# A change to a kernel

A Trainium2 kernel in Tile. Each change is traced through the code before it is run; then its result is given, and at the end why.

## The inputs

From the reference program:

~~~python
kernel_name = 'mk_adaln_ffn_d1_seqx_r4_6cd185'
~~~

The reference program's inputs, by name, type and shape:

~~~text
x: float32 [64, 64, 1024]
itok_B_0_15: int32 [64]
L0_cond_weights: float32 [16, 64, 64]
L0_ffn_qweight: int32 [1024, 768]
L0_ffn_weight_scale: float32 [1024, 1]
L0_ffn_weight_zero_point: float32 [1024, 1]
L0_ffn_bias: float32 [1024]
~~~

## The kernel

This version passes the check below.

~~~python
from contextlib import ExitStack
import concourse.bass as bass
import concourse.tile as tile
from concourse import mybir
from concourse.bass import ds, ts
from concourse._compat import with_exitstack
F32 = mybir.dt.float32
F16 = mybir.dt.float16
BF = mybir.dt.bfloat16
I32 = mybir.dt.int32
U16 = mybir.dt.uint16
AF = mybir.ActivationFunctionType
ALU = mybir.AluOpType
AX = mybir.AxisListType
QUNIT = 2.0**-24
SUMS = 2.0**-13
LARGEST = 4.0
LEAST = 2.0**-100
EXPONENT = 0x7F800000
@with_exitstack
def adaln_ffn(ctx: ExitStack, tc: tile.TileContext, x, cond, cw, qw, ws, wz, bias, out):
    nc = tc.nc
    B, C, T = x.shape
    _, NK, D = cw.shape
    N = qw.shape[2]
    P = 128
    NP = B // 2
    NG = NP // 2
    KT = T // P
    LO, HI = slice(0, C), slice(C, P)
    WARM = 43
    xf = x.rearrange("(i j) c t -> (j c) i t", j=2)
    of = out.rearrange("(i j) c t -> (j c) i t", j=2)
    const = ctx.enter_context(tc.tile_pool(name="const", bufs=1))
    xp = ctx.enter_context(tc.tile_pool(name="xp", bufs=8))
    ap = ctx.enter_context(tc.tile_pool(name="ap", bufs=2))
    hp = ctx.enter_context(tc.tile_pool(name="hp", bufs=2))
    sp = ctx.enter_context(tc.tile_pool(name="sp", bufs=4))
    unpacking = ExitStack()
    qp = unpacking.enter_context(tc.tile_pool(name="qp", bufs=3))
    ps_s = ctx.enter_context(tc.tile_pool(name="ps_s", bufs=2, space=bass.MemoryType.PSUM))
    ps_o = [ctx.enter_context(tc.tile_pool(name="ps_a", bufs=1, space=bass.MemoryType.PSUM))]
    ctx.enter_context(tc.manual_schedule())
    ctx.enter_context(nc.allow_low_precision("bounds of magnitudes alone"))
    xts = {}
    def load_pair(p, ts_=slice(0, T)):
        g, i = divmod(p, 2)
        if g not in xts:
            xts[g] = xp.tile([P, 2, T], F32, name="xt")
        nc.sync.dma_start(xts[g][:, i, ts_], xf[:, p, ts_])
    def load_x(g):
        xts[g] = xp.tile([P, 2, T], F32, name="xt")
        nc.sync.dma_start(xts[g], xf[:, 2 * g : 2 * g + 2, :])
    NW = qw.shape[1] // P
    qr = qp.tile([P, NW, N], U16, name="qr", bufs=1)
    qv = qw.rearrange("h (w p) n -> h p w n", p=P)
    def load_q(w, n=1):
        nc.sync.dma_start(qr[:, w : w + n, :], qv[0, :, w : w + n, :])
    w32 = const.tile([P, NK, D], F32, name="w32")
    cb = const.tile([NK, B], I32, name="cb")
    zsb = const.tile([P, N], F32, name="zsb")
    zsc = const.tile([P, N], F32, name="zsc")
    scb = const.tile([P, N], F32, name="scb")
    bib = const.tile([P, N], F32, name="bib")
    nc.scalar.dma_start(cb, cond.partition_broadcast(NK))
    nc.sync.dma_start(w32, cw)
    load_pair(0, slice(0, T // 2))
    load_pair(0, slice(T // 2, T))
    load_pair(1)
    load_q(0)
    load_q(1)
    load_q(2, 2)
    load_q(4, 2)
    load_pair(2)
    load_pair(3)
    nc.sync.dma_start(scb, ws.rearrange("n o -> (n o)").partition_broadcast(P))
    nc.sync.dma_start(zsb, wz.rearrange("n o -> (n o)").partition_broadcast(P))
    load_x(2)
    dummy = const.tile([P, P], BF, name="dummy")
    nc.vector.memset(dummy, 1.0)
    one = const.tile([P, 2], F32, name="one")
    nc.vector.memset(one, 0.0)
    nc.scalar.activation(one, one, AF.Copy, bias=1.0)
    wbd = const.tile([P, 2, P], F32, name="wbd")
    nc.gpsimd.memset(wbd, 0.0)
    ones = const.tile([P, P], BF, name="ones")
    nc.gpsimd.memset(ones, 0.0)
    for h in (LO, HI):
        nc.gpsimd.memset(ones[h, h], SUMS)
    all_ones = const.tile([P, P], BF, name="all_ones")
    nc.gpsimd.memset(all_ones, SUMS)
    half = const.tile([P, 2], F32, name="half")
    nc.gpsimd.memset(half, 0.0)
    for j, h in enumerate((LO, HI)):
        nc.gpsimd.memset(half[h, j : j + 1], 1.0)
    spread = const.tile([NK, P], BF, name="spread")
    nc.gpsimd.memset(spread, LARGEST)
    kio_i = const.tile([NK, 1], I32, name="kio_i")
    nc.gpsimd.iota(kio_i, pattern=[[0, 1]], base=0, channel_multiplier=1)
    kio = const.tile([NK, 1], F32, name="kio")
    nc.vector.tensor_copy(kio, kio_i)
    off = const.tile([P, P], I32, name="off")
    nc.gpsimd.iota(off, pattern=[[1, P]], base=0, channel_multiplier=-1)
    eye = const.tile([P, P], BF, name="eye")
    nc.vector.tensor_scalar(eye, off, 0, None, ALU.is_equal)
    def powers(sums, up, down, least=True):
        if least:
            nc.vector.tensor_scalar(sums, sums, LEAST, None, ALU.max)
        nc.vector.tensor_scalar(
            down.bitcast(I32), sums.bitcast(I32), EXPONENT, EXPONENT, ALU.bitwise_and, ALU.bitwise_xor
        )
        nc.vector.tensor_scalar(up.bitcast(I32), sums.bitcast(I32), EXPONENT, None, ALU.bitwise_and)
    q16 = const.tile([P, KT, N], U16, name="q16")
    qT = q16.bitcast(F16)
    def unpack(kt, n=1):
        w = kt if kt < 2 else kt - 2
        to, of_ = q16[:, kt : kt + n, :], qr[:, w : w + n, :]
        if kt in (2, 3):
            nc.vector.tensor_scalar(to, of_, 6, 63, ALU.logical_shift_right, ALU.bitwise_and)
        else:
            nc.vector.tensor_scalar(to, of_, 63, None, ALU.bitwise_and)
    tab = const.tile([P, NK, 2, D], F16, name="tab")
    wup = const.tile([P, NK], F32, name="wup")
    wupb = const.tile([P, NP], F32, name="wupb")
    wdn = const.tile([P, NK], F32, name="wdn")
    wsc = qp.tile([P, NK, D], F32, name="wsc", bufs=1)
    wmx = const.tile([P, NK], BF, name="wmx")
    tmp = {}
    def weights_largest():
        nc.vector.tensor_reduce(wmx, w32, AX.X, ALU.max, apply_absolute_value=True)
    def weights_turn():
        pt = ps_s.tile([NK, P], F32, name="pt", tag="s")
        nc.tensor.matmul(pt, lhsT=wmx, rhs=eye, start=True, stop=True)
        tmp["pt"] = pt
    def weights_diagonal():
        most = const.tile([NK, 1], F32, name="most")
        nc.vector.tensor_reduce(most, tmp["pt"], AX.X, ALU.max)
        diag = const.tile([NK, NK], BF, name="diag")
        nc.vector.tensor_scalar(diag, eye[0:NK, 0:NK], most[:, 0:1], None, ALU.mult)
        tmp["diag"] = diag
    def weights_bounds():
        pw = ps_s.tile([P, NK], F32, name="pw", tag="s")
        nc.tensor.matmul(pw, lhsT=spread, rhs=tmp["diag"], start=True, stop=True)
        tmp["pw"] = pw
    def weights_powers():
        powers(tmp["pw"], wup, wdn)
    def weights_scaled():
        nc.vector.tensor_tensor(wsc, w32, wdn.unsqueeze(2).to_broadcast([P, NK, D]), ALU.mult)
    def weights_high():
        nc.scalar.copy(tab[:, :, 0, :], wsc)
    def weights_low():
        nc.vector.tensor_tensor(tab[:, :, 1, :], wsc, tab[:, :, 0, :], ALU.subtract)
    def weights_hot():
        hot = const.tile([NK, B], BF, name="hot")
        nc.vector.tensor_scalar(hot, cb, kio[:, 0:1], None, ALU.is_equal)
        up_k = const.tile([NK, NK], F32, name="up_k")
        nc.vector.tensor_tensor(up_k, wup[0:NK, :], eye[0:NK, 0:NK], ALU.mult)
        up_1 = const.tile([NK, 1], F32, name="up_1")
        nc.vector.tensor_reduce(up_1, up_k, AX.X, ALU.add)
        up_w = const.tile([NK, P], BF, name="up_w")
        nc.vector.tensor_scalar(up_w, spread, up_1[:, 0:1], None, ALU.mult)
        tmp["hot"] = up_w, hot
    def weights_of_batches():
        up_w, hot = tmp["hot"]
        pb_ = ps_s.tile([P, B], F32, name="pb_", tag="s")
        nc.tensor.matmul(pb_, lhsT=up_w, rhs=hot, start=True, stop=True)
        for j, h in enumerate((LO, HI)):
            nc.vector.tensor_scalar(
                wupb[h], pb_.rearrange("p (i j) -> p i j", j=2)[h, :, j], 1.0 / LARGEST, None, ALU.mult
            )
    wsts = {}
    conditions = {}
    def conditions_of(p):
        conditions[p] = [
            nc.sync.value_load(cb[0:1, 2 * p + j : 2 * p + j + 1], min_val=0, max_val=NK - 1) for j in range(2)
        ]
    def select_pair(p):
        g, i = divmod(p, 2)
        if i == 0:
            wsts[g] = sp.tile([P, 2, 2, 2, D], F16, name="wst")
        if p not in conditions:
            conditions_of(p)
        for j, k in enumerate(conditions[p]):
            nc.sync.dma_start(wsts[g][:, i, :, j, :], tab[:, ds(k, 1), :, :].rearrange("p o a d -> p (o a) d"))
    def select(g):
        for p in (2 * g, 2 * g + 1):
            select_pair(p)
    st = {}
    BOTH = slice(0, 2)
    def magnitudes(g, i):
        if g not in st:
            st[g] = {
                "l1": sp.tile([P, 2], BF, name="l1"),
                "u": sp.tile([P, 2], F32, name="u"),
                "hs": sp.tile([P, 2], F32, name="hs"),
                "xs": sp.tile([P, 2], F32, name="xs"),
                "up": sp.tile([P, 2], F32, name="up"),
                "down": sp.tile([P, 2], F32, name="down"),
                "hf": ap.tile([P, 2, T], F16, name="hf"),
                "lf": ap.tile([P, 2, T], F16, name="lf"),
                "xa": ap.tile([P, 2, 2, T], F16, name="xa"),
            }
        junk = ap.tile([P, T], BF, name="junk", bufs=1)
        nc.scalar.activation(junk, xts[g][:, i, :], AF.Abs, accum_out=st[g]["l1"][:, i : i + 1])
    def bounds(g, sl=BOTH):
        pl = ps_s.tile([P, 2], F32, name="pl", tag="s")
        nc.tensor.matmul(pl[:, sl], lhsT=ones, rhs=st[g]["l1"][:, sl], start=True, stop=True)
        st[g]["pl"] = pl
    def scales(g, sl=BOTH):
        powers(st[g]["pl"][:, sl], st[g]["up"][:, sl], st[g]["down"][:, sl])
    def unscales(g):
        nc.vector.scalar_tensor_tensor(st[g]["u"], st[g]["up"], 0.25 / QUNIT, wupb[:, 2 * g : 2 * g + 2], ALU.mult, ALU.mult)
    def scales_in_full(g):
        pl = st[g]["pl"]
        powers(pl, pl, st[g]["down"])
        nc.vector.scalar_tensor_tensor(st[g]["u"], pl, 0.25 / QUNIT, wupb[:, 2 * g : 2 * g + 2], ALU.mult, ALU.mult)
    ALL = slice(0, T)
    HALVES = [slice(0, T // 2), slice(T // 2, T)]
    def split_1(g, i, ts_=ALL, sums=None):
        nc.scalar.activation(
            st[g]["hf"][:, i, ts_],
            xts[g][:, i, ts_],
            AF.Copy,
            scale=st[g]["down"][:, i : i + 1],
            accum_out=st[g]["xs"][:, i : i + 1] if sums is None else sums,
        )
    def split_2(g, i, ts_=ALL):
        nc.vector.scalar_tensor_tensor(
            st[g]["lf"][:, i, ts_],
            xts[g][:, i, ts_],
            st[g]["down"][:, i : i + 1],
            st[g]["hf"][:, i, ts_],
            ALU.mult,
            ALU.subtract,
        )
    def stack_high(g, sl=BOTH, ts_=ALL):
        hf, xa = st[g]["hf"], st[g]["xa"]
        nc.sync.dma_start(xa[LO, sl, 0, ts_], hf[LO, sl, ts_])
        nc.sync.dma_start(xa[HI, sl, 1, ts_], hf[HI, sl, ts_])
    def stack_low(g, sl=BOTH, ts_=ALL):
        lf, xa = st[g]["lf"], st[g]["xa"]
        nc.sync.dma_start(xa[HI, sl, 0, ts_], lf[LO, sl, ts_])
        nc.sync.dma_start(xa[LO, sl, 1, ts_], lf[HI, sl, ts_])
    def split_sums(g):
        xs = st[g]["xs"]
        xh = sp.tile([P, 2, 2], F16, name="xh")
        for j, (h, o) in enumerate(((LO, HI), (HI, LO))):
            nc.scalar.copy(xh[h, :, j], xs[h, :])
            for i in range(2):
                s = slice(i, i + 1)
                nc.scalar.activation(xh[o, s, j], xh[h, s, j], AF.Identity, bias=xs[h, s], scale=-1.0)
        st[g]["xh"] = xh
    def feature_sums(g):
        xh = st[g]["xh"]
        pu = ps_s.tile([P, 2, 2], F32, name="pu", tag="s")
        for i in range(2):
            for a in range(2):
                nc.tensor.matmul(
                    pu[:, i, :],
                    lhsT=wsts[g][:, i, a].rearrange("p j d -> p (j d)"),
                    rhs=xh[:, i, :],
                    start=(a == 0),
                    stop=(a == 1),
                )
        st[g]["pu"] = pu
    def unscale_sums(g):
        for j, h in enumerate((LO, HI)):
            nc.vector.scalar_tensor_tensor(
                st[g]["hs"][h, :], st[g]["pu"][h, :, j], QUNIT, st[g]["u"][h, :], ALU.mult, ALU.mult
            )
    xm = {}
    wm = const.tile([P, 2, 2], F32, name="wm")
    pb = const.tile([P, 2, 2, 2], BF, name="pb")
    st[0] = {n: const.tile([P, 2], F32, name=n + "0") for n in ("xs", "u", "hs")}
    updown = const.tile([P, 2, 2, 2], F32, name="updown")
    def early_select(p):
        for j, h in enumerate((LO, HI)):
            k = nc.gpsimd.value_load(cb[0:1, 2 * p + j : 2 * p + j + 1], min_val=0, max_val=NK - 1)
            nc.gpsimd.tensor_copy(wbd[h, p, h], w32[h, ds(k, 1), :].rearrange("p o d -> p (o d)"))
    def early_weights(p):
        wl = const.tile([P, 1], F32, name=f"wl{p}")
        nc.vector.tensor_reduce(wl, wbd[:, p, :], AX.X, ALU.max, apply_absolute_value=True)
        nc.vector.tensor_scalar(wm[:, p, :], half, wl[:, 0:1], None, ALU.mult)
    def early_sums(p):
        junk = ap.tile([P, T], BF, name="junk", bufs=1)
        nc.scalar.activation(junk, xts[0][:, p, :], AF.Copy, accum_out=st[0]["xs"][:, p : p + 1])
    def early_magnitudes(p, n, ts_, eng):
        xm[p, n] = const.tile([P, 1], F32, name=f"xm{p}{n}")
        if eng is nc.scalar:
            junk = ap.tile([P, T], BF, name="junk", bufs=1)
            nc.scalar.activation(junk[:, ts_], xts[0][:, p, ts_], AF.Abs, accum_out=xm[p, n])
        else:
            nc.vector.tensor_reduce(xm[p, n], xts[0][:, p, ts_], AX.X, ALU.max, apply_absolute_value=True)
    def early_rows(p, n):
        nc.vector.tensor_scalar(pb[:, p, n, :], wm[:, p, :], xm[p, n][:, 0:1], LEAST, ALU.mult, ALU.max)
    def early_bounds(p, parts):
        pl = ps_s.tile([P, 2], F32, name="pl", tag="s")
        for n in range(parts):
            nc.tensor.matmul(pl, lhsT=all_ones, rhs=pb[:, p, n, :], start=(n == 0), stop=(n == parts - 1))
        tmp["pl"] = pl
    def early_scales(p):
        powers(tmp["pl"], updown[:, p, 0, :], updown[:, p, 1, :], least=False)
    def early_unscales(p):
        for j, h in enumerate((LO, HI)):
            nc.vector.tensor_scalar(st[0]["u"][h, p : p + 1], updown[h, p, 0, j : j + 1], 0.5 / QUNIT, None, ALU.mult)
    def early_stage1(p, ph, kts=range(KT)):
        for kt in kts:
            nc.tensor.matmul(
                ph[:, kt % ph.shape[1], :, :], lhsT=xts[0][:, p, ts(kt, P)], rhs=wbd[:, p, :], start=True, stop=True
            )
    def early_high(p, ph, kts):
        if p not in hs_pair:
            hs_pair[p] = [hp.tile([P, KT, P], F16, name="hh"), hp.tile([P, KT, P], F16, name="hl")]
        for j, h in enumerate((LO, HI)):
            nc.scalar.activation(
                hs_pair[p][0][:, kts, h], ph[:, :, j, :], AF.Copy, scale=updown[:, p, 1, j : j + 1]
            )
    def early_low(p, ph, kts):
        hh, hl = hs_pair[p]
        for j, h in enumerate((LO, HI)):
            nc.vector.scalar_tensor_tensor(
                hl[:, kts, h], ph[:, :, j, :], updown[:, p, 1, j : j + 1], hh[:, kts, h], ALU.mult, ALU.subtract
            )
    def early_feature_sums(p):
        s = slice(p, p + 1)
        pu = ps_s.tile([P, 1], F32, name="pu", tag="s")
        nc.tensor.matmul(pu, lhsT=wbd[:, p, :], rhs=st[0]["xs"][:, s], start=True, stop=True)
        nc.vector.tensor_copy(st[0]["hs"][:, s], pu)
    def early_zero_points(p):
        g, i = divmod(p, 2)
        zt = ap.tile([P, N], F32, name="zt", bufs=3)
        nc.scalar.activation(zt, zsb, AF.Copy, scale=st[g]["hs"][:, i : i + 1])
        tmp["zt", p] = zt
    def early_out(p):
        g, i = divmod(p, 2)
        nc.vector.scalar_tensor_tensor(
            pos[p], pos[p], st[g]["u"][:, i : i + 1], tmp["zt", p], ALU.mult, ALU.subtract
        )
        tmp["res", p] = late.tile([P, N], F32, name=f"res{p}")
        nc.vector.tensor_tensor(tmp["res", p], pos[p], scb, ALU.mult)
    def early_add(p):
        g, i = divmod(p, 2)
        xt = xts[g][:, i, :]
        nc.gpsimd.tensor_tensor(xt, xt, tmp["res", p], ALU.add)
    hs_pair = {}
    def stage1(p):
        g, i = divmod(p, 2)
        ph = ps_o[2].tile([P, KT, 2, D], F32, name="ph")
        for kt in range(KT):
            for j in range(2):
                for a in range(2):
                    nc.tensor.matmul(
                        ph[:, kt, j, :],
                        lhsT=st[g]["xa"][:, i, j, ts(kt, P)],
                        rhs=wsts[g][:, i, a, j, :],
                        start=(a == 0),
                        stop=(a == 1),
                    )
        return ph.rearrange("p k j d -> p k (j d)")
    def stage1_high(p, ph, kts=slice(0, KT)):
        if p not in hs_pair:
            hs_pair[p] = [hp.tile([P, KT, P], F16, name="hh"), hp.tile([P, KT, P], F16, name="hl")]
        nc.scalar.copy(hs_pair[p][0][:, kts, :], ph[:, kts, :])
    def stage1_low(p, ph, kts=slice(0, KT)):
        hh, hl = hs_pair[p]
        nc.vector.tensor_tensor(hl[:, kts, :], ph[:, kts, :], hh[:, kts, :], ALU.subtract)
    pos = {}
    def products(po, p, kts, ks, cols, at):
        for kt in kts:
            for k in ks:
                for c, a in zip(cols, at):
                    nc.tensor.matmul(
                        po[:, a],
                        lhsT=hs_pair[p][k][:, kt, :],
                        rhs=qT[:, kt, c],
                        start=(kt == 0 and k == 0),
                        stop=(kt == KT - 1 and k == 1),
                    )
    BANKS = [slice(0, 512), slice(512, N)]
    def stage2_tiles(p, kts, ks=range(2)):
        if p not in pos:
            pos[p] = ps_o[p % 2].tile([P, N], F32, name="po", tag="po")
        products(pos[p], p, kts, ks, BANKS, BANKS)
    def stage2_bank(p, n, ks=range(2)):
        if p not in pos:
            pos[p] = ps_o[p % 2].tile([P, N], F32, name="po", tag="po")
        for k in ks:
            products(pos[p], p, range(KT), [k], [BANKS[n]], [BANKS[n]])
    def stage2(p):
        for n in range(2):
            stage2_bank(p, n)
    def add_bias(p):
        g, i = divmod(p, 2)
        xt = xts[g][:, i, :]
        nc.gpsimd.tensor_tensor(xt, xt, bib, ALU.add)
    def zero_points(p):
        g, i = divmod(p, 2)
        zt = ap.tile([P, N], F32, name="zt", bufs=3)
        nc.scalar.activation(zt, zsc, AF.Copy, scale=st[g]["hs"][:, i : i + 1])
        xt = xts[g][:, i, :]
        nc.gpsimd.tensor_tensor(xt, xt, zt, ALU.subtract)
    def scale_out(p, cols=slice(0, N), po=None):
        g, i = divmod(p, 2)
        po = pos[p][:, cols] if po is None else po
        nc.vector.scalar_tensor_tensor(po, po, st[g]["u"][:, i : i + 1], scb[:, cols], ALU.mult, ALU.mult)
    def accumulate(p, cols=slice(0, N), po=None):
        g, i = divmod(p, 2)
        po = pos[p][:, cols] if po is None else po
        nc.vector.tensor_tensor(xts[g][:, i, cols], po, xts[g][:, i, cols], ALU.add)
    def store(p, cols=slice(0, N)):
        g, i = divmod(p, 2)
        nc.sync.dma_start(of[:, p, cols], xts[g][:, i, cols])
    pc = ps_s.tile([P, P], F32, name="pc", tag="s")
    FIRST, SECOND = slice(0, 1), slice(1, 2)
    LOWER, UPPER = slice(0, KT // 2), slice(KT // 2, KT)
    for _ in range(WARM):
        nc.tensor.matmul(pc, lhsT=dummy, rhs=dummy, start=True, stop=True)
    early = ExitStack()
    ps_e = early.enter_context(tc.tile_pool(name="ps_e", bufs=2, space=bass.MemoryType.PSUM))
    ph0a, ph0b = [ps_e.tile([P, KT // 2, 2, D], F32, name="ph0") for _ in range(2)]
    ph1 = ps_e.tile([P, KT, 2, D], F32, name="ph1", bufs=1)
    HALF = [slice(0, T // 2), slice(T // 2, T)]
    early_select(0)
    early_select(1)
    for n in range(2, 6):
        conditions_of(n)
    weights_largest()
    early_weights(0)
    early_magnitudes(0, 0, HALF[0], nc.scalar)
    early_stage1(0, ph0a, range(0, 4))
    early_rows(0, 0)
    early_magnitudes(0, 1, HALF[1], nc.vector)
    early_rows(0, 1)
    early_stage1(0, ph0b, range(4, 6))
    early_bounds(0, 2)
    early_stage1(0, ph0b, range(6, KT))
    early_scales(0)
    early_high(0, ph0a, LOWER)
    early_high(0, ph0b, UPPER)
    unpack(0)
    early_stage1(1, ph1)
    weights_turn()
    early_weights(1)
    unpack(1)
    early_low(0, ph0a, LOWER)
    stage2_tiles(0, range(0, 2), [0])
    weights_diagonal()
    early_low(0, ph0b, UPPER)
    early_magnitudes(1, 0, ALL, nc.scalar)
    weights_bounds()
    stage2_tiles(0, range(0, 2), [1])
    unpack(2, 2)
    weights_powers()
    early_rows(1, 0)
    early_bounds(1, 1)
    early_scales(1)
    stage2_tiles(0, range(2, 3))
    early_high(1, ph1, slice(0, KT))
    weights_scaled()
    magnitudes(1, 0)
    unpack(4, 2)
    weights_high()
    stage2_tiles(0, range(3, 4))
    early_low(1, ph1, slice(0, KT))
    early.close()
    for n in ("b", "h"):
        ps_o.append(ctx.enter_context(tc.tile_pool(name="ps_" + n, bufs=1, space=bass.MemoryType.PSUM)))
    unpack(6, 2)
    bounds(1, FIRST)
    scales(1, FIRST)
    split_1(1, 0)
    stack_high(1, FIRST)
    load_x(3)
    magnitudes(1, 1)
    stage2_tiles(0, range(4, 6))
    weights_low()
    unpacking.close()
    late = ctx.enter_context(tc.tile_pool(name="late", bufs=1))
    bounds(1, SECOND)
    scales(1, SECOND)
    split_2(1, 0)
    stack_low(1, FIRST)
    select_pair(2)
    stage2_tiles(0, range(6, KT))
    early_sums(0)
    split_1(1, 1)
    early_sums(1)
    stage2_tiles(1, range(0, 4), [0])
    early_feature_sums(0)
    early_unscales(0)
    early_unscales(1)
    early_zero_points(0)
    stage2_tiles(1, range(0, 4), [1])
    stack_high(1, SECOND)
    split_2(1, 1)
    stack_low(1, SECOND)
    select_pair(3)
    nc.sync.dma_start(bib, bias.partition_broadcast(P))
    select_pair(4)
    select_pair(5)
    weights_hot()
    early_out(0)
    stage2_tiles(1, range(4, 7))
    magnitudes(2, 0)
    split_sums(1)
    ph = stage1(2)
    stage1_high(2, ph)
    magnitudes(2, 1)
    stage2_tiles(1, range(7, KT))
    early_feature_sums(1)
    early_zero_points(1)
    stage1_low(2, ph)
    stage2_bank(2, 0, [0])
    bounds(2)
    scales(2)
    split_1(2, 0)
    weights_of_batches()
    stage2_bank(2, 0, [1])
    unscales(1)
    unscales(2)
    split_2(2, 0)
    stack_high(2, FIRST)
    stack_low(2, FIRST)
    split_1(2, 1)
    feature_sums(1)
    unscale_sums(1)
    ph = stage1(3)
    stage1_high(3, ph)
    early_out(1)
    magnitudes(3, 0)
    magnitudes(3, 1)
    split_sums(2)
    early_zero_points(2)
    stage2_bank(2, 1)
    stage1_low(3, ph)
    split_2(2, 1)
    stack_high(2, SECOND)
    stack_low(2, SECOND)
    nc.vector.tensor_tensor(zsc, zsb, scb, ALU.mult)
    load_x(4)
    early_zero_points(3)
    select(3)
    add_bias(4)
    add_bias(5)
    add_bias(0)
    add_bias(1)
    LATE = {5: (early_add, 0), 7: (early_add, 1), 9: (add_bias, 2), 11: (early_add, 2), 13: (add_bias, 3), 15: (early_add, 3)}
    def window(p):
        g, i = divmod(p, 2)
        if p + 1 < NP:
            ph = stage1(p + 1)
        if i == 1 and g + 2 < NG:
            bounds(g + 2)
        if i == 1 and g + 1 < NG:
            feature_sums(g + 1)
        if p - 1 < 4:
            early_out(p - 1)
        else:
            scale_out(p - 1)
        if i == 1 and g + 2 < NG:
            scales_in_full(g + 2)
        if i == 1 and g + 1 < NG:
            unscale_sums(g + 1)
        if p + 1 < NP:
            stage1_high(p + 1, ph)
        if p - 1 >= 4:
            accumulate(p - 1)
            store(p - 1)
        if p + 1 < NP:
            stage1_low(p + 1, ph)
        if i == 0:
            if g + 3 < NG:
                load_x(g + 3)
            if g + 1 < NG:
                split_sums(g + 1)
            if g + 2 < NG:
                magnitudes(g + 2, 0)
                magnitudes(g + 2, 1)
            if g + 1 < NG:
                add_bias(p + 2)
                add_bias(p + 3)
            if g + 2 < NG:
                select(g + 2)
        else:
            if g + 2 < NG:
                for n in range(2):
                    split_1(g + 2, n)
                    split_2(g + 2, n)
                stack_high(g + 2)
                stack_low(g + 2)
            if g + 1 < NG:
                zero_points(p + 1)
                zero_points(p + 2)
        if p in LATE:
            what, n = LATE[p]
            what(n)
            if what is early_add:
                store(n)
        if p < NP - 1:
            stage2(p)
    for p in range(3, NP):
        window(p)
    p = NP - 1
    for cols, pool, tag in ((slice(0, 512), ps_o[1], "po"), (slice(512, 768), ps_o[2], "ph"), (slice(768, N), ps_o[0], "po")):
        po = pool.tile([P, cols.stop - cols.start], F32, name="pe", tag=tag)
        products(po, p, range(KT), range(2), [cols], [slice(0, cols.stop - cols.start)])
        scale_out(p, cols, po)
        accumulate(p, cols, po)
        store(p, cols)
_FIELDS = 4
def _by_field(a):
    return a.reshape(*a.shape[:-1], -1, _FIELDS).swapaxes(-1, -2).reshape(a.shape)
def _by_feature(a):
    return a.reshape(*a.shape[:-1], _FIELDS, -1).swapaxes(-1, -2).reshape(a.shape)
def _twice(a):
    return a[None].repeat(2, 0).transpose(0, 2, 1, 3).reshape(-1, len(a), a.shape[2])
def _words(a):
    halves = a.astype("<i4", copy=False).reshape(len(a), -1, 3).view("<u2").reshape(len(a), -1, 3, 2)
    return _by_field(halves.transpose(3, 2, 1, 0).reshape(2, -1, len(a)))
_LAYOUTS = {
    "x": _by_field,
    "itok_B_0_15": lambda a: a,
    "L0_cond_weights": _twice,
    "L0_ffn_qweight": _words,
    "L0_ffn_weight_scale": lambda a: _by_field(a[:, 0])[:, None],
    "L0_ffn_weight_zero_point": lambda a: _by_field(a[:, 0])[:, None],
    "L0_ffn_bias": _by_field,
}
_OUTS = [((64, 64, 1024), "float32")]
def kernel(**inputs):
    import numpy as _np
    import concourse.bacc as _bacc
    import concourse.tile as _tile
    from concourse import mybir as _mybir
    from concourse.bass_utils import run_bass_kernel_spmd as _run
    nc = _bacc.Bacc("TRN2", target_bir_lowering=False, num_devices=1)
    arrays, args = {}, []
    for name, layout in _LAYOUTS.items():
        a = _np.ascontiguousarray(layout(_np.ascontiguousarray(inputs[name])))
        arrays[f"in_{name}_dram"] = a
        args.append(nc.dram_tensor(f"in_{name}_dram", a.shape, _mybir.dt.from_np(a.dtype), kind="ExternalInput").ap())
    for i, (shape, dtype) in enumerate(_OUTS):
        dt = _mybir.dt.from_np(_np.dtype(dtype))
        args.append(nc.dram_tensor(f"out_{i}_dram", shape, dt, kind="ExternalOutput").ap())
    with _tile.TileContext(nc) as tc:
        adaln_ffn(tc, *args)
    r = _run(nc, [arrays], core_ids=[0])
    got = tuple(_np.ascontiguousarray(_by_feature(_np.asarray(r.results[0][f"out_{i}_dram"]))) for i in range(len(_OUTS)))
    return got[0]
~~~

## The check

Each version is built for the chip and then run in the instruction-level simulator with its race detector on. The run must end, and the outputs must be finite and agree with the reference within bounds. A version can fail by a data race, a semaphore race, a deadlock, NaN or inf, wrong values, a read of memory that it has not written, or a refusal by the build. The simulator fills memory that was never written with NaN and refuses most reads of bytes that still belong to an earlier tile. Tile gives a tile its slot at its first write; tiles of one tag take their slots in the order in which the code first writes them, while other ready work may be reordered; a deadlock over slots is found when the kernel is built.

## Change 1, to the kernel above

~~~diff
--- before.py
+++ after.py
@@ -449,18 +449,19 @@
     early_magnitudes(1, 0, ALL, nc.scalar)
     weights_bounds()
     stage2_tiles(0, range(0, 2), [1])
+    early_sums(0)
     unpack(2, 2)
     weights_powers()
     early_rows(1, 0)
+    stage2_tiles(0, range(2, 3))
     early_bounds(1, 1)
     early_scales(1)
-    stage2_tiles(0, range(2, 3))
+    stage2_tiles(0, range(3, 6))
     early_high(1, ph1, slice(0, KT))
     weights_scaled()
     magnitudes(1, 0)
     unpack(4, 2)
     weights_high()
-    stage2_tiles(0, range(3, 4))
     early_low(1, ph1, slice(0, KT))
     early.close()
     for n in ("b", "h"):
@@ -470,39 +471,37 @@
     scales(1, FIRST)
     split_1(1, 0)
     stack_high(1, FIRST)
-    load_x(3)
     magnitudes(1, 1)
-    stage2_tiles(0, range(4, 6))
+    stage2_tiles(0, range(6, KT))
     weights_low()
     unpacking.close()
     late = ctx.enter_context(tc.tile_pool(name="late", bufs=1))
-    bounds(1, SECOND)
-    scales(1, SECOND)
     split_2(1, 0)
     stack_low(1, FIRST)
     select_pair(2)
-    stage2_tiles(0, range(6, KT))
-    early_sums(0)
-    split_1(1, 1)
-    early_sums(1)
+    load_x(3)
     stage2_tiles(1, range(0, 4), [0])
     early_feature_sums(0)
     early_unscales(0)
     early_unscales(1)
     early_zero_points(0)
     stage2_tiles(1, range(0, 4), [1])
+    bounds(1, SECOND)
+    scales(1, SECOND)
+    split_1(1, 1)
+    early_out(0)
     stack_high(1, SECOND)
     split_2(1, 1)
     stack_low(1, SECOND)
+    early_sums(1)
+    magnitudes(2, 0)
+    split_sums(1)
     select_pair(3)
     nc.sync.dma_start(bib, bias.partition_broadcast(P))
     select_pair(4)
     select_pair(5)
     weights_hot()
-    early_out(0)
     stage2_tiles(1, range(4, 7))
-    magnitudes(2, 0)
-    split_sums(1)
     ph = stage1(2)
     stage1_high(2, ph)
     magnitudes(2, 1)
~~~

### Trace

1. The hunks in order.
   - Hunk 1: `early_sums(0)` moves up (`junk`, `st[0]["xs"][:, 0:1]`). `stage2_tiles(0, range(2, 3))` moves ahead of `early_bounds(1, 1)` (`ps_s` tag "s"). `stage2_tiles(0, range(3, 6))` replaces the later `range(3, 4)` and stands before `unpack(4, 2)` (`q16`, `hs_pair[0]`, `pos[0]`).
   - Hunk 2: `load_x(3)` moves below `select_pair(2)`. `range(4, 6)` becomes `range(6, KT)`. `bounds/scales(1, SECOND)` and `split_1(1, 1)` move below pair 1's first products. `early_out(0)`, `early_sums(1)`, `magnitudes(2, 0)` and `split_sums(1)` move up.

2. Sizes: T = 1024, so KT = 8; N = 1024, so `q16` is [128, 8, 1024] U16. It is a const tile, and `qT` is its F16 view. The PE operand in `products` is `rhs=qT[:, kt, c]`, with c covering columns 0:512 and 512:1024.

3. Pair 0 stationary operands: are they ready for kt 2..5? `early_high(0, ph0a, LOWER)` and `early_high(0, ph0b, UPPER)` write hh for 0..3 and 4..7. `early_low(0, ph0a, LOWER)` and `early_low(0, ph0b, UPPER)` write hl for the same ranges. All four calls precede the moved products, so this side closes.

4. Moving operand by trip.
   - kt = 0, 1: `unpack(0)` and `unpack(1)` precede them.
   - kt = 2: `unpack(2, 2)` writes `q16[:, 2:4, :]` and comes before `stage2_tiles(0, range(2, 3))`.
   - kt = 3 is the first trip of the new `range(3, 6)`, and the same unpack covers it.
   - kt = 4 is the middle trip. It reads `q16[:, 4, 0:512]` and `q16[:, 4, 512:1024]`. The writer of slices 4 and 5 is `unpack(4, 2)`, printed after `early_high(1, ...)`, `weights_scaled()` and `magnitudes(1, 0)`, all below the products.
   - kt = 5 has the same writer, likewise later.

5. Could another line have filled slices 4 and 5 earlier? `q16` is written only in `unpack`, through `to = q16[:, kt : kt + n, :]`. Calls before the products are `unpack(0)`, `unpack(1)` and `unpack(2, 2)`, which cover 0..3. `load_q` writes `qr`, not `q16`. No memset touches `q16`.

6. Could dependency tracking turn the order around? Dependencies follow the trace order of accesses. A read traced before the write makes the later `unpack(4, 2)` wait for the matmul, a write-after-read edge. No edge makes the matmul wait for the unpack. The matmuls for kt = 4 and 5 therefore read 2 × 2048 bytes per partition that nothing has written. `const` is a persistent pool opened first, so those bytes held no earlier tile; the fill is NaN.

7. The last range: `stage2_tiles(0, range(6, KT))` stands after `unpack(6, 2)`, so kt 6 and 7 are written first. Start falls at kt 0, k 0 and stop at kt 7, k 1; the two groups in `pos[0]` lie in separate banks. Each kt is issued once: 0-1, 2, 3-5, 6-7. The accumulation itself is complete.

8. Ring "s" after the move: does `pl` from `bounds(1, SECOND)` come after `pu` of `early_feature_sums(0)`? `pu` is consumed by the `tensor_copy` in that same function, and `pl` by `scales(1, SECOND)` on the following line. Two slots suffice, and no cycle appears. `st[1]["pl"]` is replaced only after `scales(1, FIRST)` has read the old one.

9. `split_1(1, 1)` needs `down[:, 1:2]`, written by `scales(1, SECOND)` just above. `split_2(1, 1)` and `stack_high(1, SECOND)` follow it. `split_sums(1)` reads both columns of xs; column 0 comes from `split_1(1, 0)` and column 1 from `split_1(1, 1)`, both earlier.

10. `early_out(0)` needs `tmp["zt", 0]`, `st[0]["u"]`, `scb` and `late`. `early_zero_points(0)`, `early_unscales(0)` and the opening of `late` all precede it. `early_sums(0)` precedes `early_feature_sums(0)`, and `early_sums(1)` precedes `early_feature_sums(1)`. `magnitudes(2, 0)` reads `xts[2]`, loaded at the start, and its `hf`, `lf` and `xa` take the second of two slots. `load_x(3)` still precedes every read of `xts[3]`.

11. Weighing: the moves in hunk 2 keep producers ahead of consumers. The fault is in hunk 1: kt 4 and 5 of `q16` are consumed before `unpack(4, 2)`, on every schedule, because the tracked edge points the wrong way. The first thing expected is a PE read of bytes never written. That read comes ahead of any NaN in the sums, so G ranks above E.

Verdict before the run: it reads memory that it has not written, or goes out of bounds (chance of passing: 2 in 100).

### Result

The version read memory that it had not written, or went out of bounds.

~~~text
RuntimeError: Attempt to read data for sbuf tensor q16_132 (id: 27) accessed memory that's uninitialized
~~~

## Trying a fix

Steps 4 to 6 found it: `q16_132` is the tile `q16`, whose slices 4 and 5 `stage2_tiles(0, range(3, 6))` reads before `unpack(4, 2)`. The writer has to come first; moving it up keeps the new order of the products.

~~~diff
--- before.py
+++ after.py
@@ -457,9 +457,9 @@
     early_bounds(1, 1)
     early_scales(1)
+    unpack(4, 2)
     stage2_tiles(0, range(3, 6))
     early_high(1, ph1, slice(0, KT))
     weights_scaled()
     magnitudes(1, 0)
-    unpack(4, 2)
     weights_high()
     early_low(1, ph1, slice(0, KT))
~~~

The vector engine now writes slices 4 and 5 before the products of kt 4 and 5, and the tracked edge makes those matmuls wait. `unpack(4, 2)` needs only `qr[:, 2:4, :]`, loaded at the start, so no circular wait appears. It still runs once, and no tile is added. The remaining risk is a fault among the moves of hunk 2 that the first one hid; their producers and slots close on recounting. Chance of passing: 92 in 100.

The patched version passed the check.

The pass confirms that moving `unpack(4, 2)` up cures the fault; the patched version was not run on a chip. The products keep the place that the change gave them. What it gives up is the order on the vector engine: `weights_scaled()` now stands behind the unpack. By the code (not run), splitting the range at kt = 4 and placing kt 4 and 5 below `unpack(4, 2)` would also do, but it returns the eight matmuls of those two kt to a later place. Hunk 2 passed only together with the rest.

## Why change 1 failed

The deciding rule is how Tile tracks dependencies: an edge follows the traced order of the accesses, so a write traced after a read waits for it and never supplies its data. Before the change `unpack(4, 2)` stood even above `stage2_tiles(0, range(3, 4))`.

A chip would be harmed too (not run): the matmuls would multiply whatever bits lie in those bytes instead of the weights, in both banks of `pos[0]`.

The trace in hindsight. The verdict before the run was right, and steps 4 to 6 decided it. Step 1 is false in "`early_out(0)`, `early_sums(1)`, `magnitudes(2, 0)` and `split_sums(1)` move up": `early_sums(1)` moves down, from before `stage2_tiles(1, range(0, 4), [0])` to after `stack_low(1, SECOND)`; nothing later depends on the slip. The first run stopped before it could test the closings of steps 7 to 10, apart from those over slots, which its build had already passed; the patched version, which leaves hunk 2 as it was, passed and bears them out together, not one by one.

To carry over. When reads of a tile are moved earlier or widened, or its writes are moved later, list for each slice read the write that fills it, here the `unpack` call for each kt, and check that it is traced first; tracking orders a later write after the read and does not supply the data.
